# A change to a kernel

A Trainium2 kernel in raw Bass. Each change is traced through the code before it is run; then its result is given, and at the end why.

## The inputs

From the reference program:

~~~python
kernel_name = 'mk_gnn_preln_d4_gnn_r16_d17e28'
~~~

The reference program's inputs, by name, type and shape:

~~~text
x: float32 [6250, 128]
src: int32 [200000]
dst: int32 [200000]
edge_type_8: int32 [200000]
node_type_4: int32 [6250]
L0_gnn_W_k: float32 [4, 128, 128]
L0_gnn_W_q: float32 [4, 128, 128]
L0_gnn_W_v: float32 [4, 128, 128]
L0_gnn_W_pre: float32 [4, 128, 128]
L0_gnn_W_a: float32 [4, 128, 128]
L0_gnn_rel_att: float32 [4, 8, 32, 32]
L0_gnn_rel_msg: float32 [4, 8, 32, 32]
L0_gnn_rel_pri: float32 [4, 8]
L0_gnn_skip: float32 [4]
L1_gnn_ln1_g: float32 [128]
L1_gnn_ln1_b: float32 [128]
L1_gnn_W: float32 [128, 128]
L1_gnn_att_src: float32 [4, 32]
L1_gnn_att_dst: float32 [4, 32]
L1_gnn_gat_b: float32 [128]
L1_gnn_ln2_g: float32 [128]
L1_gnn_ln2_b: float32 [128]
L1_gnn_w1: float32 [128, 256]
L1_gnn_b1: float32 [256]
L1_gnn_w2: float32 [256, 128]
L1_gnn_b2: float32 [128]
L2_gnn_weight: float32 [128, 128]
L2_gnn_bias: float32 [128]
L3_gnn_Wq: float32 [128, 128]
L3_gnn_Wk: float32 [128, 128]
L3_gnn_Wv: float32 [128, 128]
L3_gnn_Wo: float32 [128, 128]
L3_gnn_bo: float32 [128]
L3_gnn_W1: float32 [256, 128]
L3_gnn_b1: float32 [256]
L3_gnn_W2: float32 [128, 256]
L3_gnn_b2: float32 [128]
L3_gnn_bn1_w: float32 [128]
L3_gnn_bn1_b: float32 [128]
L3_gnn_bn2_w: float32 [128]
L3_gnn_bn2_b: float32 [128]
~~~

## The kernel

This version passes the check below. Parts that the changes do not touch are left out, as marked.

~~~python
from contextlib import ExitStack, contextmanager
import numpy as np
import concourse.bass as bass
from concourse import mybir
ALU = mybir.AluOpType
ACT = mybir.ActivationFunctionType
AX = mybir.AxisListType
F32 = mybir.dt.float32
BF16 = mybir.dt.bfloat16
I32 = mybir.dt.int32
P = 128
N = 6250
NT = -(-N // P)
NP = NT * P
TAIL = N - (NT - 1) * P
E = 200000
G = 4
GE = G * P
NG = -(-E // GE)
NV = -(-(NG + NT - 1) // G) * G
VC = 4
VP = NV // VC
# ... lines 23 to 29 stand in the diff
def bcast(ap, shape):
    return ap.unsqueeze(len(ap.shape)).broadcast_to(shape)
class Phase:
    def __init__(self, nc, name, ctx):
        self.nc, self.name, self.ctx, self.sems = nc, name, ctx, []
    def sb(self, name, shape, dt=F32):
        return self.ctx.enter_context(self.nc.sbuf_tensor(f"{self.name}_{name}", shape, dt))
    def ps(self, name, shape, dt=F32):
        return self.ctx.enter_context(self.nc.psum_tensor(f"{self.name}_{name}", shape, dt))
    def sem(self, name):
        self.sems.append(self.nc.alloc_semaphore(f"{self.name}_{name}"))
        return self.sems[-1]
# ... lines 42 to 50 left out
        self.eng, self.sem, self.n = eng, sem, 0
# ... lines 52 to 62 left out
def known(t, least):
    return not isinstance(t, int) or t >= least
class LayerNorm:
# ... lines 66 to 70 left out
    def vector(self, nc, dve):
        link = Chain(dve, self.steps)
# ... lines 73 to 83 left out
        last = nc.vector.tensor_tensor(self.out, self.out, bcast(self.rstd[:], shape), ALU.mult)
        if self.gamma is not None:
# ... lines 86 to 88 left out
            last = nc.vector.tensor_tensor(self.out, self.out, self.beta.unsqueeze(1).broadcast_to(rows), ALU.add)
# ... lines 90 to 95 left out
def plan_visits(nc, c, edge, dram, res):
    with phase(nc, "plan") as p:
        ends_i, ends_b, ends_f = p.sb("ends_i", [1, 2, NG], I32), p.sb("ends_b", [1, 2, NG], I32), p.sb("ends_f", [1, 2, NG])
# ... lines 99 to 104 left out
        dst_g, src_g, et_g = (p.sb(n, [VP, VC, GE], I32) for n in ("dst_g", "src_g", "et_g"))
        dl = p.sb("dl", [VP, GE])
        sq, hi, lo = (p.sb(n, [VP, GE], I32) for n in ("sq", "hi", "lo"))
        feat = p.sb("feat", [VP, 2, 5, GE], BF16)
        last, ia, ib = (p.sb(n, [VP, 2, GE]) for n in ("last", "ia", "ib"))
        flag = p.sb("flag", [VP, 2, GE], BF16)
        ps_first, ps_last = p.ps("ps_first", [P, 512]), p.ps("ps_last", [P, 512])
# ... lines 112 to 117 stand in the diff
        made, stored, turned, taken = (p.sem(n) for n in ("made", "stored", "turned", "taken"))
        block_row_in = p.sem("block_row_in")
        with nc.Block() as block:
            @block.sync
            def _(sp):
                sp.dma_start(ends_i[:], edge["ends"].rearrange("(o k) g -> o k g", o=1)).then_inc(loaded, 16)
# ... lines 124 to 127 left out
                with nc.allow_non_contiguous_dma(reason="a few hundred block numbers, once"):
                    sp.dma_start(dram["blocks"].rearrange("(c p) -> p c", c=VC), bvi[:]).then_inc(idx_stored, 16)
                sp.wait_ge(idx_stored, 16)
                sp.dma_start(res["blocks"][:], dram["blocks"].rearrange("(o v) -> o v", o=1)).then_inc(block_row_in, 16)
                for k in range(VC):
                    sp.wait_ge(made, k + 1)
                    sp.dma_start(dram["feat"][k * VP:(k + 1) * VP], feat[:, k % 2]).then_inc(stored, 16)
# ... lines 135 to 140 stand in the diff
                for k in range(VC):
                    for out, tab in ((dst_g, "dst"), (src_g, "src"), (et_g, "et")):
                        pool.indirect_dma_start(out[:, k, :], None, edge[tab],
                                                bass.IndirectOffsetOnAxis(ap=tvi[:, k:k + 1], axis=0)).then_inc(gathered[k], 16)
            @block.tensor
            def _(pe):
# ... lines 147 to 149 left out
                for k in range(VC):
# ... lines 151 to 153 left out
                    for ps, rows in zip(ps_t, (ia, ib, last)):
                        for g in range(G):
                            mm = nc.tensor.transpose(ps[:, g, :], rows[:, k % 2, g * P:(g + 1) * P], c["ident"][0:VP, 0:VP])
                    mm.then_inc(turned, 1)
            @block.vector
            def _(dve):
# ... lines 160 to 177 left out
                for k in range(VC):
                    link(nc.vector.tensor_scalar(junk[0:VP], csum[0:VP], vis[:, k:k + 1], 0.0, ALU.is_le, ALU.add,
                                                 accum_out=tv[:, k:k + 1]))
                    link(nc.vector.scalar_tensor_tensor(junk[0:VP], git[0:VP], tv[:, k:k + 1], base[0:VP],
                                                        ALU.is_equal, ALU.mult, accum_out=bv[:, k:k + 1]))
                link(nc.vector.tensor_tensor(bv[:], bv[:], vis[:], ALU.add))
                link(nc.vector.tensor_scalar(bv[:], bv[:], float(NT - 1), 0.0, ALU.min, ALU.max))
                link(nc.vector.tensor_scalar(shift[:], bv[:], -float(P), None, ALU.mult))
                link(nc.vector.tensor_copy(tvi[:], tv[:]))
                nc.vector.tensor_copy(bvi[:], bv[:]).then_inc(plan_ready, 1)
                dve.wait_ge(plan_ready, 1)
# ... lines 189 to 195 stand in the diff
                    s = k % 2
                    dve.wait_ge(gathered[k], 48)
                    if k >= 2:
                        dve.wait_ge(stored, 32 * (k - 1))
                    link(nc.vector.tensor_scalar(dl[:], dst_g[:, k, :], shift[:, k:k + 1], -1.0, ALU.add, ALU.max))
                    link(nc.vector.tensor_scalar(dl[:], dl[:], float(P), None, ALU.min))
                    link(nc.vector.tensor_tensor(sq[:], dl[:], dl[:], ALU.mult))
# ... lines 203 to 216 left out
def edge_pass(nc, name, c, dram, res, table, idx, width, heads, dot, softmax, acc, q=None, hist=None):
    hd = D // heads if heads else D
    hw = hd + 1
    aw = heads * hw if heads else D + 1
    weighted = heads > 0
    RING = 8
    SLOTS = 4
    with phase(nc, name) as p:
        rows = p.sb("rows", [P, RING, G, width])
# ... lines 226 to 239 stand in the diff
        drop, fade = p.sb("drop", [P, 2, 4]), p.sb("fade", [P, 2, 4])
        wv = p.sb("wv", [P, 2, G, aw])
        lo_hot, hi_hot = p.sb("lo_hot", [P, 2, G, P], BF16), p.sb("hi_hot", [P, 2, G, NT], BF16)
        ps_pick, ps_pick_t = p.ps("ps_pick", [P, GE]), p.ps("ps_pick_t", [P, GE])
        if dot:
            ps_q = [p.ps("ps_q0", [P, GE]), p.ps("ps_q1", [P, GE])]
        else:
            ps_hist = p.ps("ps_hist", [P, 512])
            ps_q = [p.ps("ps_q", [P, 512])] * 2
        ps_turn, ps_back = p.ps("ps_turn", [4, GE]), p.ps("ps_back", [P, 2, 256])
        ps_top, ps_sum = p.ps("ps_top", [P, 512]), p.ps("ps_sum", [P, 512])
        idx_in = [p.sem(f"idx_in{k}") for k in range(RING)]
        feat_in = [p.sem(f"feat_in{k}") for k in range(SLOTS)]
        seg_in = [p.sem(f"seg_in{k}") for k in range(SLOTS)]
# ... lines 254 to 264 stand in the diff
            with eng.Fori(1, NV // RING - 1) as it:
                for k in range(RING):
                    body(it * RING + k, k, it)
            for i in range(NV - RING, NV + 3):
                body(i, i % RING, i // RING)
        def at(i, k, it, d):
            if isinstance(i, int):
                if not 0 <= i + d < NV:
# ... lines 273 to 277 left out
        def block_of(eng, u):
            return eng.value_load(res["blocks"][0:1, bass.ds(u, 1)], min_val=0, max_val=NT - 1)
        wv4 = wv[:].rearrange("p s g (h w) -> p s g h w", w=hw) if weighted else None
        with nc.Block() as block:
            @block.sync
            def _(sp):
                def body(i, k, it):
                    if (v := at(i, k, it, 0)) is None:
                        return
                    u, s, t, s4, t4 = v
                    if known(u, RING):
                        sp.wait_ge(rows_in[s], t * 64)
                    sp.dma_start(idx_r[:, s, :], idx[:, bass.ds(u, 1), :].rearrange("p v g -> p (v g)")).then_inc(idx_in[s], 16)
                    if known(u, SLOTS):
                        sp.wait_ge(squares, u - (SLOTS - 1))
                    sp.dma_start(feat_r[:, s4, :], dram["feat"][bass.ds(u, 1)].rearrange("v f e -> (v f) e")).then_inc(feat_in[s4], 16)
                    if softmax:
                        if known(u, SLOTS):
# ... lines 296 to 302 stand in the diff
                nc.gpsimd.memset(turns[:], 0.0).then_inc(one, 1)
                pool.wait_ge(one, 1)
                def body(i, k, it):
                    if (v := at(i, k, it, 0)) is None:
# ... lines 307 to 309 left out
                    if known(u, RING):
                        pool.wait_ge(wv_done if weighted else sum_done, u - (RING - 1))
                    if known(u, 1):
                        pool.wait_ge(gate, u)
                    nc.gpsimd.tensor_tensor(turns[:, 0:1], turns[:, 1:2], turns[:, 1:2], ALU.add).then_inc(gate, 1)
                    for g in range(G):
                        pool.indirect_dma_start(rows[:, s, g, :], None, table,
                                                bass.IndirectOffsetOnAxis(ap=idx_r[:, s, g:g + 1], axis=0)).then_inc(rows_in[s], 16)
# ... lines 318 to 323 stand in the diff
                                     skip_group_check=True).then_inc(hist_done, 1)
                def squares_and_back(new, old):
                    if old:
                        u = old[0]
                        pe.wait_ge(run_done, u + 1)
                        if known(u, 1):
                            pe.wait_ge(marked_done, u)
                    if new:
                        u, s, t, s4, t4 = new
# ... lines 333 to 340 stand in the diff
                            mm = nc.tensor.matmul(ps_pick[:, g * P:(g + 1) * P], feat_r[:, s4, g * P:(g + 1) * P],
                                                  c["col_feat"], start=True, stop=True)
                        mm.then_inc(squares, 1)
                    if old:
                        for g in range(G):
                            mm = nc.tensor.transpose(ps_back[:, 0, g * 4:(g + 1) * 4], run[:, g * P:(g + 1) * P], c["ident"][0:4, 0:4])
# ... lines 347 to 363 stand in the diff
                    for g in range(G):
                        mm = nc.tensor.matmul(ps_q[s % 2][:, g * qw:(g + 1) * qw], pick_t[:, s4, g * P:(g + 1) * P],
                                              q[:, bass.ds(b * qw, qw)], start=True, stop=True)
                    mm.then_inc(q_done, 1)
                def turn_logits(v):
                    u, s, t, s4, t4 = v
                    pe.wait_ge(logit_done, u + 1)
# ... lines 371 to 377 stand in the diff
                    if weighted:
                        pe.wait_ge(wv_done, u + 1)
                    else:
                        pe.wait_ge(rows_in[s], t * 64 + 64)
                        pe.wait_ge(pick_done, u + 1)
                    if known(u, 1):
                        pe.wait_ge(acc_done, u)
                    for g in range(G):
                        rhs = wv[:, s % 2, g, :] if weighted else rows[:, s, g, :]
                        mm = nc.tensor.matmul(ps_sum[:, 0:aw], pick[:, s4, g * P:(g + 1) * P], rhs, start=g == 0, stop=g == G - 1)
                    mm.then_inc(sum_done, 1)
                def block_max(v):
                    u, s, t, s4, t4 = v
# ... lines 391 to 399 stand in the diff
                    pe.wait_ge(hot_done, u + 2)
                    for g in range(G):
                        mm = nc.tensor.matmul(ps_hist[:, 0:NT], lo_hot[:, s % 2, g, :], hi_hot[:, s % 2, g, :],
                                              start=False, stop=False, skip_group_check=True)
                    mm.then_inc(hist_done, 1)
                def body(i, k, it):
                    after, now, before, earlier = (at(i, k, it, d) for d in (1, 0, -1, -2))
                    squares_and_back(after, before if softmax else None)
                    if softmax and earlier:
                        spread_max(earlier)
                    if hist is not None and before:
                        count_sources(before)
                    if weighted and after:
# ... lines 413 to 422 stand in the diff
                def body(i, k, it):
                    if v := at(i, k, it, 1):
                        u, s, t, s4, t4 = v
                        act.wait_ge(squares, u + 1)
                        if known(u, SLOTS):
                            act.wait_ge(sum_done, u - (SLOTS - 1))
# ... lines 429 to 434 stand in the diff
                            act.wait_ge(drop_done, u + 1)
                            if known(u, 2):
                                act.wait_ge(acc_done, u - 1)
                            nc.scalar.activation(fade[:, s % 2, :], drop[:, s % 2, :], ACT.Exp).then_inc(fade_done, 1)
                        act.wait_ge(gap_done, u + 1)
                        if known(u, 2):
                            act.wait_ge(sum_done, u - 1)
                        nc.scalar.activation(wv4[:, s % 2, :, :, hd], gap[:].rearrange("p (g h) -> p g h", g=G), ACT.Exp).then_inc(weight_done, 1)
# ... lines 443 to 448 stand in the diff
                def running_max(v):
                    u, s, t, s4, t4 = v
# ... lines 451 to 462 stand in the diff
                    dve.wait_ge(q_done, u + 1)
                    if known(u, 1):
                        dve.wait_ge(logit_done, u)
                    if dot:
# ... lines 467 to 519 stand in the diff
                    dve.wait_ge(sum_done, u + 1)
                    nc.vector.tensor_tensor(blk, blk, ps_sum[:, 0:aw], ALU.add).then_inc(acc_done, 1)
                def weigh(v):
                    u, s, t, s4, t4 = v
                    dve.wait_ge(weight_done, u + 1)
                    w = s % 2
                    vals = (rows[:, s, :, D:2 * D].rearrange("p g (h d) -> p g h d", d=hd) if dot
                            else rows[:, s].rearrange("p g (h w) -> p g h w", w=hw)[:, :, :, 0:hd])
                    nc.vector.tensor_tensor(wv4[:, w, :, :, 0:hd], vals, bcast(wv4[:, w, :, :, hd], [P, G, heads, hd]),
                                            ALU.mult).then_inc(wv_done, 1)
                def digits(v):
                    u, s, t, s4, t4 = v
                    if known(u, 2):
                        dve.wait_ge(hist_done, u)
                    elif u == 0:
                        dve.wait_ge(hist_done, 1)
                    for g in range(G):
                        nc.vector.tensor_scalar(lo_hot[:, s % 2, g, :], c["iota_bf"][:, 0:P], res["src_lo"][:, bass.ds(u * G + g, 1)],
                                                None, ALU.is_equal)
                        ins = nc.vector.tensor_scalar(hi_hot[:, s % 2, g, :], c["iota_bf"][:, 0:NT],
                                                      res["src_hi"][:, bass.ds(u * G + g, 1)], None, ALU.is_equal)
# ... lines 541 to 564 stand in the diff
                    nc.vector.tensor_copy(hist, ps_hist[:, 0:NT]).then_inc(one, 1)
class TurnedRows:
    def __init__(self, p, nc, c, x, typed=None, tag=""):
        self.nc, self.c, self.x, self.typed = nc, c, x, typed
        self.n = T if typed is not None else 1
        self.staged_rows = p.sb(tag + "staged_rows", [P, 2, self.n, D])
        self.rows = p.sb(tag + "turned_rows", [P, 2, self.n, P])
        self.ps = p.ps(tag + "ps_turned", [P, self.n, P])
# ... lines 573 to 585 left out
    def turn(self, pe, t, s):
# ... lines 587 to 589 left out
        for y in range(self.n):
            mm = self.nc.tensor.transpose(self.ps[:, y, :], self.staged_rows[:, s, y, :], self.c["ident"])
# ... lines 592 to 622 left out
        loaded, zeroed, scaled, rel_in, steps, kv_made, kv_copied, rel_made, rel_k, rel_v, q_taken, pre_taken = (
            p.sem(n) for n in ("loaded", "zeroed", "scaled", "rel_in", "steps", "kv_made", "kv_copied", "rel_made",
                               "rel_k", "rel_v", "q_taken", "pre_taken"))
        stored = [p.sem("stored0"), p.sem("stored1")]
# ... lines 627 to 717 left out
def typed_output(nc, c, w, x, h, typed, acc, mix, dram):
    with phase(nc, "l0post") as p:
# ... lines 720 to 726 left out
        acc4 = acc.rearrange("p (t h w) -> p t h w", h=4, w=33)
        with nc.Block() as block:
# ... lines 729 to 743 left out
            def _(pe):
                def body(t, s, turn):
# ... lines 746 to 749 left out
                    for y in range(T):
                        mm = nc.tensor.matmul(ps_out[:, s, 0:D], tr.rows[:, s, y, :], wa[:, y, :], start=y == 0, stop=y == T - 1)
# ... lines 752 to 754 left out
            def _(dve):
# ... lines 756 to 774 left out
                def body(t, s, turn):
                    dve.wait_ge(tr.made, t + 1)
                    nc.vector.scalar_tensor_tensor(tile(x, t), ps_out[:, s, 0:D], alpha[:, bass.ds(t, 1)], tile(x, t),
                                                   ALU.mult, ALU.add).then_inc(done, 1)
                node_tiles(dve, body)
def gat_tables(nc, c, w, g, acc, top, ad, dram):
    with phase(nc, "l1pre") as p:
# ... lines 782 to 787 stand in the diff
        acc4 = acc.rearrange("p (t h w) -> p t h w", h=4, w=33)
        with nc.Block() as block:
            @block.sync
            def _(sp):
# ... lines 792 to 794 left out
                sp.wait_ge(table_ready, 1)
                sp.dma_start(dram["gat"].rearrange("(t p) f -> p t f", p=P), acc.rearrange("p (t f) -> p t f", t=NT)).then_inc(table_out, 16)
                sp.wait_ge(table_out, 16)
# ... lines 798 to 803 stand in the diff
            @block.tensor
            def _(pe):
                pe.wait_ge(loaded, 48)
                def body(t, s, turn):
                    tr.turn(pe, t, s)
                    pe.wait_ge(tr.copied, t + 1)
                    if known(t, 2):
# ... lines 811 to 814 left out
            def _(dve):
                link = Chain(dve, steps)
                def body(t, s, turn):
                    dve.wait_ge(tr.made, t + 1)
                    nc.vector.tensor_scalar(acc[:, bass.ds(t * 132, 132)].rearrange("p (h w) -> p h w", w=33)[:, :, 0:32],
                                            ps_out[:, s, 0:D].rearrange("p (h f) -> p h f", f=32), 1.0, None, ALU.mult).then_inc(done, 1)
                node_tiles(dve, body)
# ... lines 822 to 838 stand in the diff
        loaded, steps = p.sem("loaded"), p.sem("steps")
        acc4 = acc.rearrange("p (t h w) -> p t h w", h=4, w=33)
        with nc.Block() as block:
            @block.sync
            def _(sp):
                sp.dma_start(bias[:], row_of(w["L1_gnn_gat_b"])).then_inc(loaded, 16)
# ... lines 845 to 853 left out
def feed_forward(nc, name, c, w1, b1, w2, b2, func, x, into):
    with phase(nc, name) as p:
# ... lines 856 to 861 left out
        with nc.Block() as block:
# ... lines 863 to 872 left out
            def _(pe):
                pe.wait_ge(loaded, 64)
                def body(t, s, turn):
# ... lines 876 to 879 left out
                    for j in range(2):
                        mm = nc.tensor.matmul(ps_hid[:, j, 0:P], w1s[:, j * D:(j + 1) * D], tr.rows[:, s, 0, :], start=True, stop=True)
# ... lines 882 to 885 left out
                    for j in range(2):
                        mm = nc.tensor.matmul(ps_out[:, s, 0:D], hidden[:, s, j, :], w2s[:, j, :], start=j == 0, stop=j == 1)
# ... lines 888 to 912 left out
        steps, clipped, rooted, ready, stored = (p.sem(n) for n in ("steps", "clipped", "rooted", "ready", "stored"))
# ... lines 914 to 933 left out
        wt, bias, deg = p.sb("wt", [P, D]), p.sb("bias", [P, D]), p.sb("deg", [P, NT])
# ... lines 935 to 978 left out
        kv = p.sb("kv", [P, 2, 2 * D])
# ... lines 980 to 982 left out
        stored = [p.sem("stored0"), p.sem("stored1")]
# ... lines 984 to 1025 left out
        wt, bias = p.sb("wt", [P, D]), p.sb("bias", [P, D])
# ... lines 1027 to 1029 left out
        acc4 = acc.rearrange("p (t h w) -> p t h w", h=8, w=17)
# ... lines 1031 to 1066 left out
def batch_norm(nc, name, c, weight, bias, x, square, add_to=None):
    with phase(nc, name) as p:
        wr, br, mean, scale = (p.sb(n, [P, D]) for n in ("wr", "br", "mean", "scale"))
# ... lines 1070 to 1075 left out
        with nc.Block() as block:
# ... lines 1077 to 1097 left out
            def _(dve):
# ... lines 1099 to 1107 left out
                link(nc.vector.tensor_tensor(scale[:], scale[:], wr[:], ALU.mult))
                link(nc.vector.tensor_tensor(x, x, rows(scale[:]), ALU.mult))
                link(nc.vector.tensor_tensor(x, x, rows(br[:]), ALU.add))
                if add_to is not None:
                    link(nc.vector.tensor_tensor(add_to, add_to, x, ALU.add))
def graph_layers(nc, w, consts, out):
# ... lines 1114 to 1119 stand in the diff
        "gat": nc.dram_tensor("gat_rows", (NP, 132), F32).ap(),
        "conv": nc.dram_tensor("conv_rows", (NP, D + 1), F32).ap(),
        "kv": nc.dram_tensor("kv_rows", (NT, P, 2 * D), F32).ap(),
    }
    with ExitStack() as ctx:
# ... lines 1125 to 1139 stand in the diff
             "visit_ids": consts["visit_ids"], "group_ids": consts["group_ids"]}
        with phase(nc, "load") as p:
            loaded, steps = p.sem("loaded"), p.sem("steps")
            with nc.Block() as block:
                @block.sync
                def _(sp):
                    sp.dma_start(x[:], w["x"]).then_inc(loaded, 16)
                    sp.dma_start(kinds[:], w["node_type_4"]).then_inc(loaded, 16)
                    sp.dma_start(ident[:], consts["ident"]).then_inc(loaded, 16)
# ... lines 1149 to 1165 left out
        sums = sb("sums", [P, NT * 136])
        square = sums[:, 0:NT * D].rearrange("p (t d) -> p t d", d=D)
        def clear_sums():
            with phase(nc, "clear%d" % len(cleared)) as p:
                cleared.append(1)
                with nc.Block() as block:
                    @block.vector
                    def _(dve):
                        nc.vector.memset(sums[:], 0.0).then_inc(p.sem("zeroed"), 1)
        cleared = []
        norm_phase(nc, "ln0", x[:], h[:], square, relu=True)
# ... lines 1177 to 1189 stand in the diff
        feed_forward(nc, "ffn1", c, w["L1_gnn_w1"], w["L1_gnn_b1"], w["L1_gnn_w2"], w["L1_gnn_b2"], ACT.Gelu, h[:], x[:])
        norm_phase(nc, "ln2", x[:], h[:], square, relu=True)
        conv = sums[:, 0:NT * (D + 1)]
# ... lines 1193 to 1204 stand in the diff
        batch_norm(nc, "bn1", c, w["L3_gnn_bn1_w"], w["L3_gnn_bn1_b"], h[:], square)
        with phase(nc, "copy3") as p:
            with nc.Block() as block:
                @block.vector
                def _(dve):
                    nc.vector.tensor_copy(q[:], h[:]).then_inc(p.sem("copied"), 1)
        feed_forward(nc, "ffn3", c, w["L3_gnn_W1"], w["L3_gnn_b1"], w["L3_gnn_W2"], w["L3_gnn_b2"], ACT.Relu, h[:], q[:])
        batch_norm(nc, "bn2", c, w["L3_gnn_bn2_w"], w["L3_gnn_bn2_b"], q[:], square, add_to=x[:])
        with phase(nc, "store") as p:
            stored = p.sem("stored")
# ... lines 1215 to 1220 left out
def for_rows(nc, name, gamma, beta, x, out, square, add=None):
# ... lines 1222 to 1277 left out
~~~

## The check

Each version is built for the chip and then run in the instruction-level simulator with its race detector on. The run must end, and the outputs must be finite and agree with the reference within bounds. A version can fail by a data race, a semaphore race, a deadlock, NaN or inf, wrong values, a read of memory that it has not written, or a refusal by the build. The simulator fills memory that was never written with NaN and refuses most reads of bytes that still belong to an earlier tile. The race detector takes semaphore waits and drains, with what follows from them, as order. Queue order serves between TensorE's matmuls and transposes, except in the row-tile case below; on another engine it does not order a compute instruction's write after an earlier compute instruction's read, whatever the distance. It also counts as data races, when nothing orders them, two engines on one PSUM bank and 32-partition quadrant, reads included; two matmuls from different row tiles of one tiling mode into one bank and quadrant; and two Pool instructions in which different Q7 cores both read or both write the same 16 partitions, the cores being counted from each operand's start partition. A wait on an engine's compute instruction covers its earlier compute instructions. Most reads of SBUF or PSUM bytes last written under another tensor's name are refused, padding included.

## Change 1, to the kernel above

~~~diff
--- before.py
+++ after.py
@@ -23,7 +23,7 @@
 D = 128
 R = 8
 T = 4
-BIG = 1e30
+BIG = 2.0 ** 100
 LN_EPS = 1e-5
 LAM = 0.3
 SLOPE = 0.2
@@ -112,6 +112,7 @@
         ps_t = [p.ps(n, [P, G, VP]) for n in ("ps_ta", "ps_tb", "ps_tc")]
         lo_i, hi_i, his = p.sb("lo_i", [P, NG * G + G], I32), p.sb("hi_i", [P, NG * G + G], I32), p.sb("his", [P, NG * G + G], I32)
         n_hist = (NG + 1) * G
+        cols = [p.sb("cols_typed", [P, NV, G], I32), p.sb("cols_src", [P, NV, G], I32), p.sb("cols_last", [P, NV, G], BF16)]
         loaded, rows_ready, spread, steps, plan_ready, idx_stored = (
             p.sem(n) for n in ("loaded", "rows_ready", "spread", "steps", "plan_ready", "idx_stored"))
         gathered = [p.sem(f"gathered{k}") for k in range(VC)]
@@ -135,6 +136,10 @@
                     sp.dma_start(dram["flag"][k * VP:(k + 1) * VP], flag[:, k % 2]).then_inc(stored, 16)
                     sp.wait_ge(stored, 32 * (k + 1))
                 sp.wait_ge(block_row_in, 16)
+                sp.wait_ge(taken, VC)
+                for col, name in zip(cols, ("idx_typed", "idx_src", "last")):
+                    sp.dma_start(dram[name], col[:]).then_inc(stored, 16)
+                sp.wait_ge(stored, 32 * VC + 48)
             @block.gpsimd
             def _(pool):
                 pool.wait_ge(plan_ready, 1)
@@ -189,7 +194,7 @@
                 def take(k):
                     dve.wait_ge(turned, k + 1)
                     vs = slice(k * VP, (k + 1) * VP)
-                    for ps, out in zip(ps_t, (res["idx_typed"], res["idx_src"], res["last"])):
+                    for ps, out in zip(ps_t, cols):
                         ins = nc.vector.tensor_copy(out[:, vs, :], ps[:].rearrange("p g v -> p v g"))
                     ins.then_inc(taken, 1)
                 for k in range(VC):
@@ -226,14 +231,18 @@
         idx_r = p.sb("idx_r", [P, RING, G], I32)
         feat_r = p.sb("feat_r", [5, SLOTS, GE], BF16)
         flag_r = p.sb("flag_r", [4, SLOTS, GE], BF16)
-        last_r = p.sb("last_r", [P, SLOTS, G])
+        last_r = p.sb("last_r", [P, SLOTS, G], BF16)
         pick = p.sb("pick", [P, SLOTS, GE])
-        pick_t = p.sb("pick_t", [P, SLOTS, GE])
+        pick_t = p.sb("pick_t", [P, SLOTS, GE], F32 if dot else BF16)
+        pick_b = p.sb("pick_b", [P, SLOTS, GE], BF16) if softmax else None
+        pick_tb = (p.sb("pick_tb", [P, SLOTS, GE], BF16) if dot else pick_t) if softmax else None
         prod = p.sb("prod", [P, GE])
-        logit = p.sb("logit", [P, 2, G * max(heads, 1)])
+        logit = p.sb("logit", [P, SLOTS, G * max(heads, 1)])
         gap = p.sb("gap", [P, G * max(heads, 1)])
         run = p.sb("run", [4, GE])
-        marked = p.sb("marked", [P, G, 5])
+        ends = p.sb("ends", [P, G, 4])
+        ends_hi, ends_lo = p.sb("ends_hi", [P, G, 5], BF16), p.sb("ends_lo", [P, G, 5], BF16)
+        top_hi, top_lo = p.sb("top_hi", [P, 4], BF16), p.sb("top_lo", [P, 4], BF16)
         absent = p.sb("absent", [P, 1])
         turns = p.sb("turns", [1, 2])
         top = p.sb("top", [P, 4])
@@ -254,11 +263,12 @@
         rows_in = [p.sem(f"rows_in{k}") for k in range(RING)]
         (squares, pick_done, pick_t_done, q_done, prod_done, logit_done, turn_done, run_done, back_done, marked_done,
          top_part, absent_done, top_done, drop_done, ref_done, gap_part, gap_done, weight_done, wv_done, fade_done,
-         sum_done, faded, acc_done, one, hot_done, hist_done, top_kept, gate) = (p.sem(n) for n in (
+         sum_done, faded, acc_done, one, hot_done, hist_done, top_kept, gate, ends_done, ends_high, top_high,
+         top_split, pick_b_done, pick_tb_done, edge_logit, zeroed) = (p.sem(n) for n in (
             "squares", "pick_done", "pick_t_done", "q_done", "prod_done", "logit_done", "turn_done", "run_done",
             "back_done", "marked_done", "top_part", "absent_done", "top_done", "drop_done", "ref_done", "gap_part",
             "gap_done", "weight_done", "wv_done", "fade_done", "sum_done", "faded", "acc_done", "one", "hot_done",
-            "hist_done", "top_kept", "gate"))
+            "hist_done", "top_kept", "gate", "ends_done", "ends_high", "top_high", "top_split", "pick_b_done", "pick_tb_done", "edge_logit", "zeroed"))
         def visits(eng, body, ahead):
             for i in range(-ahead, RING):
                 body(i, i % RING, i // RING)
@@ -296,7 +306,7 @@
                             sp.wait_ge(run_done, u - (SLOTS - 1))
                             sp.wait_ge(marked_done, u - (SLOTS - 1))
                         sp.dma_start(flag_r[:, s4, :], dram["flag"][bass.ds(u, 1), :].broadcast_to([4, GE])).then_inc(seg_in[s4], 16)
-                        sp.dma_start(last_r[:, s4, :], res["last"][:, bass.ds(u, 1), :].rearrange("p v g -> p (v g)")).then_inc(seg_in[s4], 16)
+                        sp.dma_start(last_r[:, s4, :], dram["last"][:, bass.ds(u, 1), :].rearrange("p v g -> p (v g)")).then_inc(seg_in[s4], 16)
                 visits(sp, body, 0)
             @block.gpsimd
             def _(pool):
@@ -318,6 +328,8 @@
                 visits(pool, body, 0)
             @block.tensor
             def _(pe):
+                if softmax:
+                    pe.wait_ge(zeroed, 1)
                 if hist is not None:
                     pe.wait_ge(hot_done, 1)
                     nc.tensor.matmul(ps_hist[:, 0:NT], lo_hot[:, 0, 0, :], hi_hot[:, 0, 0, :], start=True, stop=False,
@@ -333,8 +345,8 @@
                         pe.wait_ge(feat_in[s4], t4 * 16 + 16)
                         if known(u, 1):
                             if weighted:
-                                pe.wait_ge(pick_t_done, u)
-                            pe.wait_ge(pick_done, u)
+                                pe.wait_ge(pick_tb_done if softmax and dot else pick_t_done, u)
+                            pe.wait_ge(pick_b_done if softmax else pick_done, u)
                         if weighted:
                             nc.tensor.matmul(ps_pick_t[:], c["col_feat"], feat_r[:, s4, :], start=True, stop=True)
                         for g in range(G):
@@ -347,17 +359,19 @@
                         mm.then_inc(back_done, 1)
                 def spread_max(v):
                     u, s, t, s4, t4 = v
-                    pe.wait_ge(top_done, u + 1)
+                    pe.wait_ge(top_split, u + 1)
+                    pe.wait_ge(pick_tb_done if dot else pick_t_done, u + 1)
                     if known(u, 1):
                         pe.wait_ge(gap_part, u)
                     for g in range(G):
-                        mm = nc.tensor.matmul(ps_back[:, 1, g * 4:(g + 1) * 4], pick_t[:, s4, g * P:(g + 1) * P], top[:],
-                                              start=True, stop=True)
+                        for part in (top_hi, top_lo):
+                            mm = nc.tensor.matmul(ps_back[:, 1, g * 4:(g + 1) * 4], pick_tb[:, s4, g * P:(g + 1) * P], part[:],
+                                                  start=part is top_hi, stop=part is top_lo)
                     mm.then_inc(ref_done, 1)
                 def spread_q(v):
                     u, s, t, s4, t4 = v
                     b = block_of(pe, u)
-                    qw = D if dot else 4
+                    qw = D if dot else 12
                     pe.wait_ge(pick_t_done, u + 1)
                     if known(u, 2 if dot else 1):
                         pe.wait_ge(prod_done, u - 1 if dot else u)
@@ -371,7 +385,7 @@
                     if known(u, 1):
                         pe.wait_ge(run_done, u)
                     for g in range(G):
-                        mm = nc.tensor.transpose(ps_turn[:, g * P:(g + 1) * P], logit[:, s % 2, g * 4:(g + 1) * 4], c["ident"])
+                        mm = nc.tensor.transpose(ps_turn[:, g * P:(g + 1) * P], logit[:, s4, g * 4:(g + 1) * 4], c["ident"])
                     mm.then_inc(turn_done, 1)
                 def sum_rows(v):
                     u, s, t, s4, t4 = v
@@ -391,9 +405,11 @@
                     pe.wait_ge(marked_done, u + 1)
                     if known(u, 1):
                         pe.wait_ge(top_done, u)
+                    pe.wait_ge(pick_b_done, u + 1)
                     for g in range(G):
-                        mm = nc.tensor.matmul(ps_top[:, 0:5], pick[:, s4, g * P:(g + 1) * P], marked[:, g, :],
-                                              start=g == 0, stop=g == G - 1)
+                        for part in (ends_hi, ends_lo):
+                            mm = nc.tensor.matmul(ps_top[:, 0:5], pick_b[:, s4, g * P:(g + 1) * P], part[:, g, :],
+                                                  start=g == 0 and part is ends_hi, stop=g == G - 1 and part is ends_lo)
                     mm.then_inc(top_part, 1)
                 def count_sources(v):
                     u, s, t, s4, t4 = v
@@ -413,10 +429,10 @@
                         spread_q(after)
                     if softmax and now:
                         turn_logits(now)
+                    if softmax and before:
+                        block_max(before)
                     if earlier:
                         sum_rows(earlier)
-                    if softmax and before:
-                        block_max(before)
                 visits(pe, body, 1)
             @block.scalar
             def _(act):
@@ -429,6 +445,10 @@
                         if weighted:
                             nc.scalar.activation(pick_t[:, s4, :], ps_pick_t[:], ACT.Relu, bias=1.0, scale=-1.0).then_inc(pick_t_done, 1)
                         nc.scalar.activation(pick[:, s4, :], ps_pick[:], ACT.Relu, bias=1.0, scale=-1.0).then_inc(pick_done, 1)
+                        if softmax and dot:
+                            nc.scalar.activation(pick_tb[:, s4, :], ps_pick_t[:], ACT.Relu, bias=1.0, scale=-1.0).then_inc(pick_tb_done, 1)
+                        if softmax:
+                            nc.scalar.activation(pick_b[:, s4, :], ps_pick[:], ACT.Relu, bias=1.0, scale=-1.0).then_inc(pick_b_done, 1)
                     if weighted and (v := at(i, k, it, -2)):
                         u, s, t, s4, t4 = v
                         if softmax:
@@ -443,6 +463,8 @@
                 visits(act, body, 1)
             @block.vector
             def _(dve):
+                if softmax:
+                    nc.vector.memset(ends_lo[:, :, 4], 0.0).then_inc(zeroed, 1)
                 if hist is not None:
                     nc.vector.memset(lo_hot[:, 0, 0, :], 0.0)
                     nc.vector.memset(hi_hot[:, 0, 0, :], 0.0).then_inc(hot_done, 1)
@@ -451,12 +473,20 @@
                     dve.wait_ge(seg_in[s4], t4 * 32 + 32)
                     dve.wait_ge(turn_done, u + 1)
                     nc.vector.tensor_tensor_scan(run[:], flag_r[:, s4, :], ps_turn[:], -BIG, ALU.add, ALU.max).then_inc(run_done, 1)
-                def mark_last(v):
+                def ends_a(v):
                     u, s, t, s4, t4 = v
                     dve.wait_ge(back_done, u + 1)
-                    nc.vector.tensor_tensor(marked[:, :, 0:4], ps_back[:, 0, 0:4 * G].rearrange("p (g h) -> p g h", g=G),
-                                            bcast(last_r[:, s4, :], [P, G, 4]), ALU.mult)
-                    nc.vector.tensor_copy(marked[:, :, 4], last_r[:, s4, :]).then_inc(marked_done, 1)
+                    nc.vector.tensor_tensor(ends[:], ps_back[:, 0, 0:4 * G].rearrange("p (g h) -> p g h", g=G),
+                                            bcast(last_r[:, s4, :], [P, G, 4]), ALU.mult).then_inc(ends_done, 1)
+                def ends_b(v):
+                    u, s, t, s4, t4 = v
+                    dve.wait_ge(ends_done, u + 1)
+                    nc.vector.tensor_copy(ends_hi[:, :, 0:4], ends[:]).then_inc(ends_high, 1)
+                def ends_c(v):
+                    u, s, t, s4, t4 = v
+                    dve.wait_ge(ends_high, u + 1)
+                    nc.vector.tensor_copy(ends_hi[:, :, 4], last_r[:, s4, :])
+                    nc.vector.tensor_tensor(ends_lo[:, :, 0:4], ends[:], ends_hi[:, :, 0:4], ALU.subtract).then_inc(marked_done, 1)
                 def logits_a(v):
                     u, s, t, s4, t4 = v
                     dve.wait_ge(rows_in[s], t * 64 + 64)
@@ -467,53 +497,74 @@
                         nc.vector.tensor_tensor(prod[:].rearrange("p (g d) -> p g d", g=G), rows[:, s, :, 0:D],
                                                 ps_q[s % 2][:].rearrange("p (g d) -> p g d", g=G), ALU.mult).then_inc(prod_done, 1)
                     else:
-                        nc.vector.tensor_tensor(prod[:, 0:4 * G].rearrange("p (g h) -> p g h", g=G),
+                        nc.vector.reduce_sum(prod[:, 0:4 * G].rearrange("p (g h) -> p g h", g=G),
+                                             ps_q[0][:, 0:12 * G].rearrange("p (g k h) -> p g h k", g=G, k=3), AX.X).then_inc(prod_done, 1)
+                def logits_a2(v):
+                    u, s, t, s4, t4 = v
+                    if not dot:
+                        dve.wait_ge(prod_done, u + 1)
+                        nc.vector.tensor_tensor(prod[:, 4 * G:8 * G].rearrange("p (g h) -> p g h", g=G),
                                                 rows[:, s].rearrange("p g (h w) -> p g h w", w=hw)[:, :, :, hd],
-                                                ps_q[0][:, 0:4 * G].rearrange("p (g h) -> p g h", g=G), ALU.add).then_inc(prod_done, 1)
+                                                prod[:, 0:4 * G].rearrange("p (g h) -> p g h", g=G), ALU.add).then_inc(edge_logit, 1)
                 def logits_b(v):
                     u, s, t, s4, t4 = v
                     dve.wait_ge(prod_done, u + 1)
-                    if known(u, 2):
-                        dve.wait_ge(gap_done, u - 1)
+                    if known(u, SLOTS):
+                        dve.wait_ge(gap_done, u - (SLOTS - 1))
                     if dot:
-                        nc.vector.reduce_sum(logit[:, s % 2, :], prod[:].rearrange("p (k d) -> p k d", d=hd), AX.X).then_inc(logit_done, 1)
+                        nc.vector.reduce_sum(logit[:, s4, :], prod[:].rearrange("p (k d) -> p k d", d=hd), AX.X).then_inc(logit_done, 1)
                     else:
-                        nc.vector.scalar_tensor_tensor(logit[:, s % 2, :], prod[:, 0:4 * G], SLOPE, prod[:, 0:4 * G],
+                        dve.wait_ge(edge_logit, u + 1)
+                        nc.vector.scalar_tensor_tensor(logit[:, s4, :], prod[:, 4 * G:8 * G], SLOPE, prod[:, 4 * G:8 * G],
                                                        ALU.mult, ALU.max).then_inc(logit_done, 1)
-                def raise_max(v):
-                    u, s, t, s4, t4 = v
-                    b = block_of(dve, u)
-                    kept = res["top"][:, bass.ds(b * 4, 4)]
+                def raise_a(v):
+                    u, s, t, s4, t4 = v
                     dve.wait_ge(top_part, u + 1)
                     nc.vector.tensor_scalar(absent[:], ps_top[:, 4:5], BIG, -BIG, ALU.mult, ALU.add).then_inc(absent_done, 1)
+                def raise_b(v):
+                    u, s, t, s4, t4 = v
+                    kept = res["top"][:, bass.ds(block_of(dve, u) * 4, 4)]
                     dve.wait_ge(absent_done, u + 1)
                     if known(u, 1):
                         dve.wait_ge(top_kept, u)
                     nc.vector.scalar_tensor_tensor(top[:], ps_top[:, 0:4], absent[:, 0:1], kept, ALU.add, ALU.max).then_inc(top_done, 1)
+                    return kept
+                def raise_c(v, kept):
+                    u, s, t, s4, t4 = v
                     dve.wait_ge(top_done, u + 1)
+                    nc.vector.tensor_copy(top_hi[:], top[:]).then_inc(top_high, 1)
                     nc.vector.tensor_tensor(drop[:, s % 2, :], kept, top[:], ALU.subtract).then_inc(drop_done, 1)
+                def raise_d(v, kept):
+                    u, s, t, s4, t4 = v
+                    dve.wait_ge(top_high, u + 1)
+                    nc.vector.tensor_tensor(top_lo[:], top[:], top_hi[:], ALU.subtract).then_inc(top_split, 1)
                     dve.wait_ge(drop_done, u + 1)
                     nc.vector.tensor_scalar(kept, top[:], 1.0, None, ALU.mult).then_inc(top_kept, 1)
-                def gaps(v):
+                def gap_a(v):
+                    u, s, t, s4, t4 = v
+                    dve.wait_ge(ref_done, u + 1)
+                    nc.vector.tensor_tensor(gap[:], logit[:, s4, :], ps_back[:, 1, 0:4 * G], ALU.subtract).then_inc(gap_part, 1)
+                def gap_b(v):
                     u, s, t, s4, t4 = v
                     if softmax:
-                        dve.wait_ge(ref_done, u + 1)
-                        nc.vector.tensor_tensor(gap[:], logit[:, s % 2, :], ps_back[:, 1, 0:4 * G], ALU.subtract).then_inc(gap_part, 1)
                         dve.wait_ge(gap_part, u + 1)
-                        nc.vector.tensor_scalar(gap[:], gap[:], 0.0, None, ALU.min).then_inc(gap_done, 1)
+                        nc.vector.tensor_scalar(gap[:], gap[:], 60.0, None, ALU.min).then_inc(gap_done, 1)
                     else:
                         dve.wait_ge(logit_done, u + 1)
-                        nc.vector.tensor_scalar(gap[:], logit[:, s % 2, :], -5.0, 5.0, ALU.max, ALU.min).then_inc(gap_done, 1)
-                def add_sums(v):
-                    u, s, t, s4, t4 = v
-                    b = block_of(dve, u)
-                    blk = acc[:, bass.ds(b * aw, aw)]
+                        nc.vector.tensor_scalar(gap[:], logit[:, s4, :], -5.0, 5.0, ALU.max, ALU.min).then_inc(gap_done, 1)
+                def fade_sums(v):
+                    u, s, t, s4, t4 = v
+                    blk = acc[:, bass.ds(block_of(dve, u) * aw, aw)]
                     if softmax:
                         dve.wait_ge(fade_done, u + 1)
                         if known(u, 1):
                             dve.wait_ge(acc_done, u)
                         nc.vector.tensor_tensor(blk.rearrange("p (h w) -> p h w", w=hw), blk.rearrange("p (h w) -> p h w", w=hw),
                                                 bcast(fade[:, s % 2, :], [P, heads, hw]), ALU.mult).then_inc(faded, 1)
+                    return blk
+                def add_sums(v, blk):
+                    u, s, t, s4, t4 = v
+                    if softmax:
                         dve.wait_ge(faded, u + 1)
                     elif known(u, 1):
                         dve.wait_ge(acc_done, u)
@@ -541,24 +592,43 @@
                     ins.then_inc(hot_done, 1)
                 def body(i, k, it):
                     now, before, earlier, oldest = (at(i, k, it, d) for d in (0, -1, -2, -3))
+                    kept = blk = None
                     if softmax and before:
                         running_max(before)
                     if softmax and earlier:
-                        raise_max(earlier)
+                        raise_a(earlier)
                     if hist is not None and now:
                         digits(now)
                     if weighted and now:
                         logits_a(now)
-                    if weighted and earlier:
-                        gaps(earlier)
+                    if softmax and earlier:
+                        kept = raise_b(earlier)
                     if weighted and now:
+                        logits_a2(now)
+                    if softmax and before:
+                        ends_a(before)
+                    if softmax and earlier:
+                        raise_c(earlier, kept)
+                    if weighted and now and dot:
+                        logits_b(now)
+                    if softmax and earlier:
+                        raise_d(earlier, kept)
+                    if weighted and now and not dot:
                         logits_b(now)
                     if oldest:
-                        add_sums(oldest)
+                        blk = fade_sums(oldest)
+                    if softmax and before:
+                        ends_b(before)
+                    if oldest:
+                        add_sums(oldest, blk)
+                    if softmax and earlier:
+                        gap_a(earlier)
+                    if softmax and before:
+                        ends_c(before)
+                    if weighted and earlier:
+                        gap_b(earlier)
                     if weighted and earlier:
                         weigh(earlier)
-                    if softmax and before:
-                        mark_last(before)
                 visits(dve, body, 0)
                 if hist is not None:
                     dve.wait_ge(hist_done, NV + 1)
@@ -782,6 +852,9 @@
         wt = p.sb("wt", [P, D])
         att = p.sb("att", [P, 2, D])
         part = p.sb("part", [P, NT, D])
+        a_sum, a_self, t_hi = p.sb("a_sum", [P, NT, 4]), p.sb("a_self", [P, NT, 4]), p.sb("t_hi", [P, NT, 4], BF16)
+        t_lo = p.sb("t_lo", [P, NT, 4], BF16)
+        self_gap, self_exp = p.sem("self_gap"), p.sem("self_exp")
         tr = TurnedRows(p, nc, c, g)
         ps_out = p.ps("ps_out", [P, 2, 512])
         loaded, steps, done, table_ready, table_out = (p.sem(n) for n in ("loaded", "steps", "done", "table_ready", "table_out"))
@@ -798,6 +871,8 @@
             @block.scalar
             def _(act):
                 node_tiles(act, lambda t, s, turn: tr.copy(act, t, s))
+                act.wait_ge(self_gap, 1)
+                nc.scalar.activation(a_self[:], a_self[:], ACT.Exp).then_inc(self_exp, 1)
             @block.gpsimd
             def _(pool):
                 node_tiles(pool, lambda t, s, turn: tr.stage(pool, t, s))
@@ -822,17 +897,29 @@
                 dve.wait_ge(done, NT)
                 dve.wait_ge(loaded, 48)
                 rows4 = part[:].rearrange("p t (h f) -> p t h f", f=32)
-                for i, out in ((0, acc4[:, :, :, 32]), (1, ad.rearrange("p (t h) -> p t h", h=4))):
+                for i, out in ((0, acc4[:, :, :, 32]), (1, a_sum[:])):
                     for hh in range(4):
                         ins = nc.vector.tensor_tensor(rows4[:, :, hh, :], acc4[:, :, hh, 0:32],
                                                       att[:, i, 32 * hh:32 * hh + 32].unsqueeze(1).broadcast_to([P, NT, 32]), ALU.mult)
                     link(ins)
                     link(nc.vector.reduce_sum(out, rows4, AX.X))
                 top3 = top.rearrange("p (t h) -> p t h", h=4)
-                link(nc.vector.tensor_tensor(top3, acc4[:, :, :, 32], ad.rearrange("p (t h) -> p t h", h=4), ALU.add))
-                nc.vector.scalar_tensor_tensor(top, top, SLOPE, top, ALU.mult, ALU.max).then_inc(table_ready, 1)
+                link(nc.vector.tensor_tensor(a_self[:], acc4[:, :, :, 32], a_sum[:], ALU.add))
+                nc.vector.scalar_tensor_tensor(a_self[:], a_self[:], SLOPE, a_self[:], ALU.mult, ALU.max).then_inc(table_ready, 1)
+                ad4 = ad.rearrange("p (t k h) -> p t k h", k=3, h=4)
+                for k in range(3):
+                    link(nc.vector.tensor_copy(ad4[:, :, k, :], a_sum[:]))
+                    if k < 2:
+                        link(nc.vector.tensor_tensor(a_sum[:], a_sum[:], ad4[:, :, k, :], ALU.subtract))
+                dve.wait_ge(table_ready, 1)
+                link(nc.vector.tensor_copy(t_hi[:], a_self[:]))
+                link(nc.vector.tensor_tensor(t_lo[:], a_self[:], t_hi[:], ALU.subtract))
+                link(nc.vector.tensor_tensor(top3, t_hi[:], t_lo[:], ALU.add))
+                nc.vector.tensor_tensor(a_self[:], a_self[:], top3, ALU.subtract).then_inc(self_gap, 1)
                 dve.wait_ge(table_out, 16)
-                link(nc.vector.memset(acc4[:, :, :, 32], 1.0))
+                dve.wait_ge(self_exp, 1)
+                link(nc.vector.tensor_copy(acc4[:, :, :, 32], a_self[:]))
+                link(nc.vector.tensor_tensor(acc4[:, :, :, 0:32], acc4[:, :, :, 0:32], bcast(a_self[:], [P, NT, 4, 32]), ALU.mult))
 def gat_output(nc, c, w, h, acc, g):
     with phase(nc, "l1post") as p:
         bias = p.sb("bias", [P, D])
@@ -1114,6 +1201,9 @@
     dram = {
         "blocks": nc.dram_tensor("visit_blocks", (NV,), I32).ap(),
         "feat": nc.dram_tensor("visit_features", (NV, 5, GE), BF16).ap(),
+        "idx_typed": nc.dram_tensor("visit_typed_sources", (P, NV, G), I32).ap(),
+        "idx_src": nc.dram_tensor("visit_sources", (P, NV, G), I32).ap(),
+        "last": nc.dram_tensor("visit_segment_ends", (P, NV, G), BF16).ap(),
         "flag": nc.dram_tensor("visit_flags", (NV, GE), BF16).ap(),
         "kv_typed": nc.dram_tensor("kv_typed", (NT, P, R * 2 * D), F32).ap(),
         "pre": nc.dram_tensor("pre_rows", (P, NT, D), F32).ap(),
@@ -1125,15 +1215,14 @@
         def sb(name, shape, dt=F32):
             return ctx.enter_context(nc.sbuf_tensor(name, shape, dt))
         x = sb("x", [P, NT, D])
-        top, a_dst, out_deg = sb("top", [P, NT * 4]), sb("a_dst", [P, NT * 4]), sb("out_deg", [P, NT])
+        top, out_deg = sb("top", [P, NT * 4]), sb("out_deg", [P, NT])
+        a_dst = sb("a_dst", [P, NT * 12], BF16)
         typed, kinds = sb("typed", [P, NT, T]), sb("kinds", [P, NT], I32)
         ident, ones, ones_last = sb("ident", [P, P]), sb("ones", [P, P]), sb("ones_last", [P, P])
         col_f, col_feat = sb("col_f", [5, P]), sb("col_feat", [5, P], BF16)
         iota_f, iota_bf = sb("iota_f", [P, P]), sb("iota_bf", [P, P], BF16)
         res = {
             "blocks": sb("block_row", [1, NV], I32), "top": top,
-            "idx_typed": sb("idx_typed", [P, NV, G], I32), "idx_src": sb("idx_src", [P, NV, G], I32),
-            "last": sb("last_cols", [P, NV, G]),
             "src_lo": sb("src_lo", [P, NV * G], BF16), "src_hi": sb("src_hi", [P, NV * G], BF16),
         }
         c = {"ident": ident[:], "col_feat": col_feat[:], "iota_bf": iota_bf[:], "ones": ones[:], "ones_last": ones_last[:],
@@ -1177,13 +1266,13 @@
         typed_tables(nc, c, w, h[:], typed[:], q[:], dram)
         clear_sums()
         q2 = q[:].rearrange("p t d -> p (t d)")
-        edge_pass(nc, "edges0", c, dram, res, dram["kv_typed"].rearrange("t p (r f) -> (t p r) f", r=R), res["idx_typed"][:],
+        edge_pass(nc, "edges0", c, dram, res, dram["kv_typed"].rearrange("t p (r f) -> (t p r) f", r=R), dram["idx_typed"],
                   2 * D, 4, True, True, sums[:, 0:NT * 132], q=q2)
         typed_output(nc, c, w, x[:], h[:], typed[:], sums[:, 0:NT * 132], q[:], dram)
         norm_phase(nc, "ln1", x[:], h[:], square, relu=True)
         for_rows(nc, "ln1g", w["L1_gnn_ln1_g"], w["L1_gnn_ln1_b"], h[:], q[:], square)
         gat_tables(nc, c, w, q[:], sums[:, 0:NT * 132], top[:], a_dst[:], dram)
-        edge_pass(nc, "edges1", c, dram, res, dram["gat"], res["idx_src"][:], 132, 4, False, True, sums[:, 0:NT * 132],
+        edge_pass(nc, "edges1", c, dram, res, dram["gat"], dram["idx_src"], 132, 4, False, True, sums[:, 0:NT * 132],
                   q=a_dst[:], hist=out_deg[:])
         gat_output(nc, c, w, h[:], sums[:, 0:NT * 132], q[:])
         for_rows(nc, "ln2g", w["L1_gnn_ln2_g"], w["L1_gnn_ln2_b"], q[:], h[:], square, add=x[:])
@@ -1193,12 +1282,12 @@
         conv3 = conv.rearrange("p (t f) -> p t f", t=NT)
         conv_table(nc, h[:], out_deg[:], conv3, dram)
         clear_sums()
-        edge_pass(nc, "edges2", c, dram, res, dram["conv"], res["idx_src"][:], D + 1, 0, False, False, conv)
+        edge_pass(nc, "edges2", c, dram, res, dram["conv"], dram["idx_src"], D + 1, 0, False, False, conv)
         conv_output(nc, c, w, x[:], conv3, q[:])
         norm_phase(nc, "ln3", x[:], h[:], square, relu=True)
         attention_tables(nc, c, w, h[:], q[:], dram)
         clear_sums()
-        edge_pass(nc, "edges3", c, dram, res, dram["kv"].rearrange("t p f -> (t p) f"), res["idx_src"][:], 2 * D, 8, True, False,
+        edge_pass(nc, "edges3", c, dram, res, dram["kv"].rearrange("t p f -> (t p) f"), dram["idx_src"], 2 * D, 8, True, False,
                   sums[:], q=q2)
         hn = square
         attention_output(nc, c, w, h[:], sums[:], q[:], h[:])
~~~

### Trace

1. Hunks in order.
   - `BIG` becomes 2^100.
   - The plan phase stages `cols` in SBUF; SP stores them to new DRAM tensors, waiting on `taken` and adding to `stored`.
   - `edge_pass` gains bf16 `last_r`, `pick_b`, `pick_tb`, `ends_hi/lo` and `top_hi/lo`, an F32 `ends`, a four-slot `logit`, and eight semaphores.
   - `last_r` is loaded from DRAM. PE waits once on `zeroed`; its `squares` waits change.
   - `spread_max` and `block_max` become hi/lo matmul pairs in `ps_back` and `ps_top`. `spread_q` uses width 12. `block_max` moves before `sum_rows`.
   - ACT makes two more masks. DVE work is split and reordered.
   - `gat_tables` splits `ad` into three bf16 parts and scales the self term by an exponential.
   - Three persistent SBUF tensors go; `a_dst` becomes [128, 588] bf16.

2. Plan store. NG=391, NT=49, NV=440, VP=110. `take(k)` fills `cols` rows k*110 to k*110+109, so four takes write all 440, and `ins.then_inc(taken, 1)` covers the two earlier copies. SP has already waited `stored` to 128; three DMAs take it to 176, which equals `32 * VC + 48`. Could DVE's wait on `stored` be met by these? Its largest is 64, at k=3, before the fourth take, while the new DMAs follow `taken >= 4`. Closed. Dtypes match (I32, I32, BF16), so no cast lands on an HWDGE queue.

3. Space. Removed persistent bytes per partition: 3*1760*4 = 21120. Added: `cols` 17600 in plan; about 8.5 KiB in edges0; 392 for `a_dst`; 2352 in gat_tables. Every phase shrinks.

4. Semaphore tuple: 36 targets against 36 names, in the same order. With 8 idx, 4 feat, 4 seg and 8 rows that is 60 for the phase.

5. Operand types. edges0: `pick_t` F32 with q F32; `pick_tb` BF16 with `top_hi/lo` BF16. edges1: `pick_t` BF16 with `a_dst` BF16; `pick_tb` is `pick_t`. edges3: F32 with F32. `block_max` is bf16 on both sides. PSUM writes are TensorE's fp32. The largest b=48 reads columns 576..587 of 588.

6. Accumulation bits. `spread_max` starts each g with hi and adds lo at once. The Trainium skill's PSUM page says `first_mm` clears bits over the whole bank, not data. Does a later g harm an earlier one? Each g is complete before the next start. `block_max` starts only at g=0 hi and all eight matmuls share columns 0..4. No other matmul falls between. `ends_lo` column 4 is zeroed and `zeroed` awaited by PE, so the presence sum is exactly 1 or 0, and `absent` is 0 or -2^100.

7. `ps_back`, one bank shared by two halves. Take i=10. PE transposes visit 9 after `run_done >= 10`, issued in DVE body 10 after `gap_a(7)` of body 9, so that half-1 read is over. `spread_max(8)` waits `top_split >= 9`, raised by `raise_d(8)`. Is `ends_a(9)`, a half-0 read, over by then? DVE issues `ends_a(before)` ahead of `raise_c` and `raise_d`, and the wait covers it. `gap_a(8)` waits `ref_done >= 9`. The next transposes need `run_done >= 11`, again after it. No bank collision.

8. `ends` buffers, i=10. `ends_a(9)` overwrites `ends`, last read by `ends_c(8)`. It waits `back_done >= 10`; PE waited `marked_done >= 9` first, which is `ends_c(8)`. `ends_b(9)` overwrites `ends_hi`, read by `block_max(8)`; `raise_a(8)` in the same body waited `top_part >= 9`. `ends_lo` follows the same wait. RAW edges use `ends_done` and `ends_high`.

9. `top` buffers. `raise_b(8)` waits `top_kept >= 8`, covering every earlier read of `top`. `top_hi` is rewritten in `raise_c(8)`; `spread_max(7)` read it, and `gap_a(7)` waited `ref_done >= 8`. `absent` rewritten: `raise_b(7)` read it and `raise_c(7)` waited `top_done`. `drop[0]` at visit 8: ACT read visit 6, whose `fade_done >= 7` was awaited by `fade_sums(6)` in body 9. The write to `kept` waits `drop_done`.

10. Masks and logits. ACT issues pick_t, pick, pick_tb, pick_b; PE waits the last, so both source banks are free. Slot reuse waits `sum_done >= u - 3`, visit u-4; `block_max` and `spread_max` for that visit precede its `sum_rows` on PE. `logit[s4]` waits `gap_done >= u - 3`, covering gap reads; PE's read is covered by `turn_done`. For edges1, `prod` halves are rewritten after `logit_done >= u`, and RAW goes through `prod_done` and `edge_logit`.

11. Cycles, i=10. PE: squares(11) and back(9), `spread_max(8)`, count, `spread_q(11)`, turn(10), `block_max(9)`, `sum_rows(8)`. DVE up to `raise_d(8)` needs `turn_done` 10, `top_part` 9 and `q_done` 11 from PE body 9, and `back_done` 10 from the start of body 10. `spread_q(11)` needs `prod_done` 11, earlier in DVE body 10. turn(10) needs `logits_b(10)`, before any wait on turn(10). `block_max(9)` needs `ends_c(9)`, behind `gap_a(8)`, whose `ref_done` PE has given, and `add_sums(7)`, whose sum came in PE body 9. `weigh(8)` needs ACT, which needs squares(11) and `gap_b(8)`. `sum_rows(8)` is last. No cycle. Start: visit 0's masks come in ACT body -1. End: i=442 adds visit 439.

12. edges1 numbers. `ps_q` holds g*12+k*4+h and `ad4` is (t k h); the reduce sums k. Matches.

13. gat_tables. The loop makes three splits with links between. SP stores `acc` after `table_ready`; DVE rewrites it only after `table_out` and `self_exp`. ACT's Exp waits `self_gap` and works on `a_self` alone. The denominator gets exp(a_self - top) and the 128 values are scaled by the same, consistent with `top3` = hi+lo.

14. Values. `ref` is top to roughly 2^-17 relative, so for tops near 10 the weights move by under 1e-4. Unpicked edges have ref 0, and the 60 cap bounds the exponential near 1e26, times an exact zero mask. -2^100 is exact in bf16 and doubled stays finite.

15. The left-out lines of plan and load could still name a removed `res` entry; nothing printed does. The riskiest access is PE's write to half 1 of `ps_back` beside DVE's half-0 read, closed by `pe.wait_ge(top_split, u + 1)` with `ends_a` issued before `raise_d`. The forecast is a pass.

Verdict before the run: it passes the check (chance of passing: 84 in 100).

### Result

The version passed the check.

## Why change 1 passed

A near version deadlocked:

~~~text
DeadlockException: Deadlock detected!
simulate(): machine quiescent with 15 timeline(s) still parked — deadlock:
  Core 0: DVE waits for an instruction of its own.
  The program has branches, so an instruction said to be still to come may never run.
  Core 0: DVE is stuck at I-3834 (TensorReduce, kernel.py:515): edges0_gap_done (Sem140) is 0 and must be >= 1. DVE I-3847 (TensorSca
~~~

From that version to this one:

~~~diff
--- before.py
+++ after.py
@@ -238,5 +238,5 @@
         pick_tb = (p.sb("pick_tb", [P, SLOTS, GE], BF16) if dot else pick_t) if softmax else None
         prod = p.sb("prod", [P, GE])
-        logit = p.sb("logit", [P, 2, G * max(heads, 1)])
+        logit = p.sb("logit", [P, SLOTS, G * max(heads, 1)])
         gap = p.sb("gap", [P, G * max(heads, 1)])
         run = p.sb("run", [4, GE])
@@ -386,5 +386,5 @@
                         pe.wait_ge(run_done, u)
                     for g in range(G):
-                        mm = nc.tensor.transpose(ps_turn[:, g * P:(g + 1) * P], logit[:, s % 2, g * 4:(g + 1) * 4], c["ident"])
+                        mm = nc.tensor.transpose(ps_turn[:, g * P:(g + 1) * P], logit[:, s4, g * 4:(g + 1) * 4], c["ident"])
                     mm.then_inc(turn_done, 1)
                 def sum_rows(v):
@@ -510,11 +510,11 @@
                     u, s, t, s4, t4 = v
                     dve.wait_ge(prod_done, u + 1)
-                    if known(u, 2):
-                        dve.wait_ge(gap_done, u - 1)
+                    if known(u, SLOTS):
+                        dve.wait_ge(gap_done, u - (SLOTS - 1))
                     if dot:
-                        nc.vector.reduce_sum(logit[:, s % 2, :], prod[:].rearrange("p (k d) -> p k d", d=hd), AX.X).then_inc(logit_done, 1)
+                        nc.vector.reduce_sum(logit[:, s4, :], prod[:].rearrange("p (k d) -> p k d", d=hd), AX.X).then_inc(logit_done, 1)
                     else:
                         dve.wait_ge(edge_logit, u + 1)
-                        nc.vector.scalar_tensor_tensor(logit[:, s % 2, :], prod[:, 4 * G:8 * G], SLOPE, prod[:, 4 * G:8 * G],
+                        nc.vector.scalar_tensor_tensor(logit[:, s4, :], prod[:, 4 * G:8 * G], SLOPE, prod[:, 4 * G:8 * G],
                                                        ALU.mult, ALU.max).then_inc(logit_done, 1)
                 def raise_a(v):
@@ -544,5 +544,5 @@
                     u, s, t, s4, t4 = v
                     dve.wait_ge(ref_done, u + 1)
-                    nc.vector.tensor_tensor(gap[:], logit[:, s % 2, :], ps_back[:, 1, 0:4 * G], ALU.subtract).then_inc(gap_part, 1)
+                    nc.vector.tensor_tensor(gap[:], logit[:, s4, :], ps_back[:, 1, 0:4 * G], ALU.subtract).then_inc(gap_part, 1)
                 def gap_b(v):
                     u, s, t, s4, t4 = v
@@ -552,5 +552,5 @@
                     else:
                         dve.wait_ge(logit_done, u + 1)
-                        nc.vector.tensor_scalar(gap[:], logit[:, s % 2, :], -5.0, 5.0, ALU.max, ALU.min).then_inc(gap_done, 1)
+                        nc.vector.tensor_scalar(gap[:], logit[:, s4, :], -5.0, 5.0, ALU.max, ALU.min).then_inc(gap_done, 1)
                 def fade_sums(v):
                     u, s, t, s4, t4 = v
~~~

The weakest place is the score buffer between `logits_b(now)` and `gap_b(earlier)`. In DVE body u the change issues `logits_b(u)` before `gap_b(u-2)`.

With two slots, `logits_b` waited `gap_done >= u - 1`, the increment of `gap_b(u-2)`, which stands later in the same body. At u=2 that asks for 1 while the count is 0. The message shows this: a TensorReduce in edges0 stuck on `edges0_gap_done`, "is 0 and must be >= 1", with DVE waiting for its own instruction. I-3847, a later DVE instruction, is likely `gap_b(0)`'s `tensor_scalar`; the text is cut.

The passing version keeps `SLOTS` = 4 slots and waits `dve.wait_ge(gap_done, u - (SLOTS - 1))`, visit u-4, whose `gap_b` was issued in body u-2. `s4` in the writer, `turn_logits`, `gap_a` and `gap_b` makes that wait sufficient for reuse. In the earlier kernel two slots worked because `gaps(earlier)` preceded `logits_b(now)`.

The deciding rule is from the code and message: an engine waiting on its own later instruction never proceeds. The Trainium skill's tensor engine page gives VectorE a strict FIFO. The simulator pass settles nothing about the chip.

The trace in hindsight. The forecast was right. Step 10 came closest: it named `gap_done >= u - 3` as cover for slot reuse. It did not place that wait against `gap_b` in DVE's own order, and step 11's cycle search passed over it, testing `logits_b(10)` without its `gap_done >= 7`, given by `gap_b(6)` in body 8.

Step 3, "about 8.5 KiB in edges0", is false: 8192 + 128 + 64 + 80 + 16 - 80 - 32 = 8368 bytes, about 8.2 KiB; the conclusion stands.

Step 15 left open whether an unseen line names a removed `res` entry; the completed run settles that. Step 14's "tops near 10" was a guess; the pass shows only that the outputs stay within bounds.

To carry over. When a change moves a buffer's producer ahead of its consumer on one in-order engine, compare the producer's reuse wait with the body in which the releasing instruction is issued, starting at the first trip where the wait applies. The slot count must grow with the wait's distance.
